# A change to a kernel

A Trainium2 kernel in raw Bass. Each change is traced through the code before it is run; then its result is given, and at the end why.

## The inputs

From the reference program:

~~~python
kernel_name = 'mk_perceiver_d2_seqx_r8_890e76'
~~~

The reference program's inputs, by name, type and shape:

~~~text
x: float32 [32, 64, 256]
ctx_512: float32 [32, 1601, 64]
L0_xattn_Wq: float32 [2048, 256]
L0_xattn_w_kc_q: float32 [16, 128, 192]
L0_xattn_w_kc_kv: float32 [16, 128, 64]
L0_xattn_W_qr: float32 [16, 192, 64]
L0_xattn_W_kr: float32 [16, 64, 64]
L0_xattn_Wo: float32 [256, 2048]
L0_attn_w_qkv: float32 [768, 256]
L0_attn_b_qkv: float32 [768]
L0_attn_w_out: float32 [256, 256]
L0_attn_b_out: float32 [256]
L0_ffn_Wr: float32 [16, 256]
L0_ffn_br: float32 [16]
L0_ffn_W1: float32 [1024, 256]
L0_ffn_W2: float32 [256, 1024]
L1_xattn_Wq: float32 [256, 256]
L1_xattn_Wkv_expand: float32 [512, 64]
L1_xattn_Wout: float32 [256, 256]
L1_attn_Wq: float32 [256, 2048]
L1_attn_bq: float32 [2048]
L1_attn_Wk: float32 [256, 128]
L1_attn_bk: float32 [128]
L1_attn_Wv: float32 [256, 128]
L1_attn_bv: float32 [128]
L1_attn_Wo: float32 [2048, 256]
L1_attn_bo: float32 [256]
L1_ffn_Wr: float32 [256, 8]
L1_ffn_We: float32 [8, 256, 256]
L1_ffn_be: float32 [8, 256]
~~~

## The kernel

This version passes the check below. Parts that the changes do not touch are left out, as marked.

~~~python
from contextlib import ExitStack
import concourse.bass as bass
from concourse import mybir
ALU = mybir.AluOpType
ACT = mybir.ActivationFunctionType
AX = mybir.AxisListType
F32 = mybir.dt.float32
F16 = mybir.dt.float16
I32 = mybir.dt.int32
P = 128
B, S, D = 32, 64, 256
L, DC = 1601, 64
H = 16
TOK = B * S
NT = TOK // P
KT = -(-L // P)
KEYS = KT * P
FULL_P = L // KT
QC = H * S
PAIRS = 2 * (-(-KT // 2))
UNITS = 2 * KT
CH = 416
NCH = KEYS // CH
QT = QC // P
MAXES = QT * NCH
RING = PAIRS // 2
GT = 4
NG = NT // GT
GTOK = GT * P
EPS = 1e-5
def pair_of(u):
    return divmod(u, 2) if u < UNITS - 2 else (PAIRS - 2 + u - (UNITS - 2), 0)
def units_through(k):
    return min(2 * k + 2, UNITS - 2) + max(0, k - (PAIRS - 3))
FIRST_U = 6
LAST_U = 22
SUMS_U, SPREAD_U, OUT_U = 7, 10, 15
def chunks_by(u):
    return 0 if u < FIRST_U else min(MAXES, -(-MAXES * (u - FIRST_U + 1) // (LAST_U - FIRST_U + 1)))
class Steps:
    def __init__(self, engine, sem, base=0):
        self.engine, self.sem, self.base, self.n = engine, sem, base, 0
    def then(self, instruction, passed=None):
        instruction.then_inc(self.sem, 1)
        self.n += 1
        self.engine.wait_ge(self.sem, self.base + self.n)
        if passed:
            self.engine.sem_inc(passed, 1)
LN_STEPS = 14
# ... lines 50 to 67 left out
        last = dve.tensor_scalar(out_tiles[t], x_tiles[t], mv[:, t, 0:1], root[:, t:t + 1], ALU.subtract, ALU.mult)
    return last
def part_one(nc, a, x_res, ident):
    with ExitStack() as ctx:
        def sb(name, shape, dt=F32):
            return ctx.enter_context(nc.sbuf_tensor(name, shape, dt))
        def sem(name):
            return ctx.enter_context(nc.semaphore(name))
        to_query = sb("to_query", [P, 2, H, DC])
        to_out = sb("to_out", [P, H, D])
        y_cols = sb("y_cols", [P, 2, TOK])
        fold(nc, a, x_res, ident, to_query, to_out, y_cols)
        cos = sb("cos", [P, KT, DC])
        sin = sb("sin", [P, KT, DC])
        raw = [sb(f"raw{j}", [P, KT, DC]) for j in range(2)]
        turned = sb("turned", [P, KT, DC])
        product = sb("product", [P, KT, DC])
        kv = [sb(f"kv{j}", [P, KT, 2, DC]) for j in range(2)]
        k_high = [sb(f"k_high{j}", [P, KEYS], F16) for j in range(2)]
        k_low = [sb(f"k_low{j}", [P, KEYS], F16) for j in range(2)]
        q_both = [sb(f"q_both{j}", [P, H, S], F16) for j in range(2)]
        q_shift = [sb(f"q_shift{j}", [P, H, S], F16) for j in range(2)]
        q_hi = sb("q_hi", [P, H // 2, P], F16)
        q_lo = sb("q_lo", [P, H // 2, P], F16)
        ident16 = sb("ident16", [P, P], F16)
        pick = sb("pick", [P, QT, QT])
        unpick = sb("unpick", [P, QT, P])
# ... lines 95 to 97 left out
        probs = [sb(f"probs{r}", [P, 2, 512]) for r in range(RING)]
# ... lines 99 to 102 left out
        s_bank = [ctx.enter_context(nc.psum_tensor(f"s_bank{k}", [P, 512], F32)) for k in range(2)]
        m_bank = [ctx.enter_context(nc.psum_tensor(f"m_bank{k}", [P, 512], F32)) for k in range(2)]
        v_bank = [ctx.enter_context(nc.psum_tensor(f"v_bank{k}", [P, 512], F32)) for k in range(2)]
        w_bank = [ctx.enter_context(nc.psum_tensor(f"w_bank{k}", [P, 512], F32)) for k in range(2)]
        consts_in = sem("consts_in")
        keys_in = [sem(f"keys_in{j}") for j in range(2)]
        rope_products = sem("rope_products")
        rope_done = sem("rope_done")
# ... lines 111 to 113 left out
        query_low = sem("query_low")
        stacked = sem("stacked")
        turned_ready = sem("turned_ready")
        key_high = sem("key_high")
        key_low = sem("key_low")
# ... lines 119 to 124 left out
        score_ready = sem("score_ready")
        exp_done = sem("exp_done")
        value_done = sem("value_done")
        held_done = sem("held_done")
        sum_added = sem("sum_added")
        sum_ready = sem("sum_ready")
        inverted = sem("inverted")
        spread_ready = sem("spread_ready")
        doubled = sem("doubled")
        norm_done = sem("norm_done")
        out_ready = sem("out_ready")
        x_added = sem("x_added")
        block = ctx.enter_context(nc.Block())
        def walk(engine, first, step):
            first()
            step(0, True, False)
            with engine.Fori(1, NT - 1) as i:
                step(i, False, False)
            step(NT - 1, False, True)
        @block.sync
        def _(sp):
            sp.dma_start(cos[:, :, :], a["cos"]).then_inc(consts_in, 16)
            sp.dma_start(sin[:, :, :], a["sin"]).then_inc(consts_in, 16)
            sp.dma_start(ident16[:, :], a["ident16"]).then_inc(consts_in, 16)
            sp.dma_start(pick[:, :, :], a["pick"]).then_inc(consts_in, 16)
            sp.dma_start(unpick[:, :, :], a["unpick"]).then_inc(consts_in, 16)
            for j in range(2):
                sp.dma_start(k_low[j][DC:P, :], a["k_rows"]).then_inc(consts_in, 16)
                sp.dma_start(q_shift[j][DC:P, :, :], a["q_rows"]).then_inc(consts_in, 16)
            def load(b, j):
                src = a["ctx"][bass.ds(b, 1), :, :].rearrange("a l d -> (a l) d")
                sp.dma_start(raw[j][0:FULL_P, :, :], src[0:FULL_P * KT, :].rearrange("(p t) d -> p t d", t=KT)).then_inc(keys_in[j], 16)
                sp.dma_start(raw[j][FULL_P:P, :, :], src[L - (P - FULL_P) * KT:L, :].rearrange("(p t) d -> p t d", t=KT)).then_inc(keys_in[j], 16)
            def first():
                load(0, 0)
                load(1, 1)
            def step(i, is_first, is_last):
                for j in range(2):
                    if not is_last:
                        sp.wait_ge(rope_done, 2 * i + j + 1)
                        load(2 * i + j + 2, j)
            walk(sp, first, step)
        @block.gpsimd
        def _(pool):
            def step(i, is_first, is_last):
                for j in range(2):
                    b = 2 * i + j
                    done = PAIRS * b
                    for k in range(2, PAIRS):
                        tp, half = divmod(k, 2)
                        pool.wait_ge(exp_done, UNITS * b + units_through(k))
                        if tp == 1:
                            if not is_first:
                                pool.wait_ge(sum_ready, b - 1)
                            op = pool.tensor_tensor(sums[j][:, half, :, :], probs[half][:, :, :], probs[k % RING][:, :, :], ALU.add)
                        else:
                            pool.wait_ge(sum_added, done + k - 3)
                            w = 2 if 2 * tp + 1 < KT else 1
                            op = pool.tensor_tensor(sums[j][:, half, 0:w, :], sums[j][:, half, 0:w, :], probs[k % RING][:, 0:w, :], ALU.add)
                        op.then_inc(sum_added, 1)
                        if k >= PAIRS - 2:
                            pool.wait_ge(sum_added, done + (PAIRS - 3 if half == 0 else PAIRS - 1))
                            pool.tensor_tensor(sums[j][:, half, 0, :], sums[j][:, half, 0, :], sums[j][:, half, 1, :], ALU.add).then_inc(sum_added, 1)
            walk(pool, lambda: None, step)
        @block.scalar
        def _(act):
            def query_copy(tile):
                for piece in range(2):
                    act.wait_ge(query_ready, 2 * tile + piece + 1)
                    if not (isinstance(tile, int) and tile == 0):
                        act.wait_ge(stacked, 2 * tile)
                    act.activation(q_hi[:, 4 * piece:4 * piece + 4, :].rearrange("p a t -> p (a t)"), w_bank[piece][:, :], ACT.Copy).then_inc(query_high, 1)
            def key_copy(b, j, n):
                w = min(4 * P, KEYS - 512 * n)
                act.wait_ge(turned_ready, 4 * b + n + 1)
                act.activation(k_high[j][:, 512 * n:512 * n + w], w_bank[n % 2][:, 0:w], ACT.Copy).then_inc(key_high, 1)
            def double(b, j):
                act.wait_ge(rope_done, b + 1)
                act.activation(kv[j][:, :, 1, :], kv[j][:, :, 0, :], ACT.Copy).then_inc(doubled, 1)
            def shift_copy(b, j):
                for c in range(2):
                    act.wait_ge(shift_ready, 2 * b + c + 1)
                    act.activation(q_shift[j][DC:DC + 2, 8 * c:8 * c + 8, :].rearrange("p h s -> p (h s)"), w_bank[c][0:2, :], ACT.Copy).then_inc(shift_placed, 1)
            def first():
                act.wait_ge(consts_in, 16 * 9)
                query_copy(0)
                double(0, 0)
                for n in range(4):
                    key_copy(0, 0, n)
                shift_copy(0, 0)
            def step(i, is_first, is_last):
                for j in range(2):
                    b = 2 * i + j
                    ahead = not (is_last and j == 1)
                    for u in range(UNITS):
                        k, t2 = pair_of(u)
                        act.wait_ge(score_ready, UNITS * b + u + 1)
                        if t2 == 0 and not (is_first and j == 0 and k < RING):
                            act.wait_ge(value_done, PAIRS * b + k - RING + 1)
                            kk = k - RING
                            bb = b
                            if kk < 0:
                                kk, bb = kk + PAIRS, b - 1
                            done = kk + 1 if kk < 2 else (kk if kk == PAIRS - 1 else kk - 1)
                            act.wait_ge(sum_added, PAIRS * bb + done)
                        act.activation(probs[k % RING][:, t2, :], s_bank[u % 2][:, :], ACT.Exp).then_inc(exp_done, 1)
                        if ahead:
                            if j == 1 and u == 1:
                                query_copy(i + 1)
                            if u == 1:
                                double(b + 1, 1 - j)
                            if u == 24:
                                shift_copy(b + 1, 1 - j)
                            if u in (3, 4, 5, 6):
                                key_copy(b + 1, 1 - j, u - 3)
                    for half in range(2):
                        act.wait_ge(value_done, PAIRS * (b + 1))
                        if not (is_first and j == 0):
                            act.wait_ge(norm_done, 2 * b)
                        act.activation(held[:, half, :], v_bank[half][:, :], ACT.Copy).then_inc(held_done, 1)
            walk(act, first, step)
        @block.vector
        def _(dve):
            def rope(b, j):
                dve.wait_ge(keys_in[j], 32 * ((b - j) // 2 + 1) if isinstance(b, int) else 16 * (b - j) + 32)
                if not (isinstance(b, int) and b < 2):
                    dve.wait_ge(value_done, PAIRS * (b - 1))
                dve.tensor_tensor(product[:, :, :], raw[j][:, :, :], cos[:, :, :], ALU.mult).then_inc(rope_products, 1)
                dve.tensor_tensor(turned[:, :, 0:32], raw[j][:, :, 32:64], sin[:, :, 0:32], ALU.mult).then_inc(rope_products, 1)
                dve.tensor_tensor(turned[:, :, 32:64], raw[j][:, :, 0:32], sin[:, :, 32:64], ALU.mult).then_inc(rope_products, 1)
                dve.wait_ge(rope_products, 3 * b + 3)
                dve.tensor_tensor(kv[j][:, :, 0, :], product[:, :, :], turned[:, :, :], ALU.add).then_inc(rope_done, 1)
            def query_lows(tile):
                for piece in range(2):
                    dve.wait_ge(query_high, 2 * tile + piece + 1)
                    hi = q_hi[:, 4 * piece:4 * piece + 4, :].rearrange("p a t -> p (a t)")
                    lo = q_lo[:, 4 * piece:4 * piece + 4, :].rearrange("p a t -> p (a t)")
                    dve.tensor_tensor(lo, w_bank[piece][:, :], hi, ALU.subtract).then_inc(query_low, 1)
            def stack(b, j):
                dve.wait_ge(query_low, 2 * (b // 2) + 2 if isinstance(b, int) else b - j + 2)
                for e in range(2):
                    src = slice(DC * e, DC * e + DC)
                    dve.tensor_copy(q_both[j][0:DC, e::2, :], q_hi[src, :, S * j:S * j + S])
                    dve.tensor_copy(q_shift[j][0:DC, e::2, :], q_hi[src, :, S * j:S * j + S])
                    last = dve.tensor_copy(q_both[j][DC:P, e::2, :], q_lo[src, :, S * j:S * j + S])
                last.then_inc(stacked, 1)
            def key_lows(b, j):
                for n in range(4):
                    w = min(4 * P, KEYS - 512 * n)
                    dve.wait_ge(key_high, 4 * b + n + 1)
                    dve.tensor_tensor(k_low[j][0:DC, 512 * n:512 * n + w], w_bank[n % 2][0:DC, 0:w], k_high[j][0:DC, 512 * n:512 * n + w], ALU.subtract).then_inc(key_low, 1)
            def chunk(b, n):
                dve.wait_ge(chunk_ready, MAXES * b + n + 1)
                dve.tensor_reduce(maxes[:, n // NCH, n % NCH:n % NCH + 1], m_bank[n % 2][:, 0:CH], AX.X, ALU.max).then_inc(chunk_max, 1)
            def shift(b):
                dve.wait_ge(chunk_max, MAXES * (b + 1))
                dve.tensor_reduce(neg_max[:, :], maxes[:, :, :], AX.X, ALU.max, negate=True).then_inc(max_steps, 1)
                dve.wait_ge(max_steps, 2 * b + 1)
                dve.tensor_copy(neg_max2[:, :, 0], neg_max[:, :]).then_inc(max_steps, 1)
                dve.wait_ge(max_steps, 2 * b + 2)
                dve.tensor_tensor(neg_max2[:, :, 1], neg_max[:, :], neg_max2[:, :, 0], ALU.subtract).then_inc(shift_known, 1)
            def invert(b):
                dve.wait_ge(sum_ready, b + 1)
                dve.reciprocal(inv[0:QT, :], w_bank[0][0:QT, 0:P]).then_inc(inverted, 1)
            def normalise(b, j, half, tile):
                dve.wait_ge(spread_ready, 2 * b + half + 1)
                dve.wait_ge(held_done, 2 * b + half + 1)
                if j == 0 and not (isinstance(b, int) and b == 0) and half == 0:
                    dve.wait_ge(out_ready, tile)
                dve.tensor_tensor(mixed[:, 8 * half:8 * half + 8, j, :], held[:, half, :].rearrange("p (h s) -> p h s", h=8),
                                  w_bank[half][:, :].rearrange("p (h s) -> p h s", h=8), ALU.mult).then_inc(norm_done, 1)
            def add_out(tile):
                dve.wait_ge(out_ready, tile + 1)
                xt = x_res[:, bass.ds(tile, 1), :].rearrange("p a d -> p (a d)")
                dve.tensor_tensor(xt, w_bank[0][:, 0:D], xt, ALU.add).then_inc(x_added, 1)
            def first():
                dve.memset(inv[:, :], 0.0).then_inc(const_made, 1)
                dve.wait_ge(consts_in, 16 * 9)
                rope(0, 0)
                query_lows(0)
                stack(0, 0)
                key_lows(0, 0)
                for n in range(MAXES):
                    chunk(0, n)
                shift(0)
            def step(i, is_first, is_last):
                for j in range(2):
                    b = 2 * i + j
                    ahead = not (is_last and j == 1)
                    behind = not (is_first and j == 0)
                    if ahead:
                        rope(b + 1, 1 - j)
                        if j == 1:
                            query_lows(i + 1)
                        stack(b + 1, 1 - j)
                        key_lows(b + 1, 1 - j)
                    for u in range(UNITS):
                        if ahead:
                            for n in range(chunks_by(u - 1), chunks_by(u)):
                                chunk(b + 1, n)
                        if behind and u == SUMS_U:
                            invert(b - 1)
                        if behind and u in (SPREAD_U, SPREAD_U + 1):
                            normalise(b - 1, 1 - j, u - SPREAD_U, i)
                        if u == OUT_U and j == 0 and not is_first:
                            add_out(i - 1)
                    if ahead:
                        shift(b + 1)
            walk(dve, first, step)
            invert(B - 1)
            for half in range(2):
                normalise(B - 1, 1, half, NT - 1)
            add_out(NT - 1)
        @block.tensor
        def _(pe):
            def queries(tile, after):
                for piece in range(2):
                    after(piece)
                    for pair in range(4):
                        for c in range(2):
                            h = 8 * piece + 2 * pair
                            last = pe.matmul(w_bank[piece][:, P * pair:P * pair + P],
                                             to_query[:, c, h:h + 2, :].rearrange("p h d -> p (h d)"),
                                             y_cols[:, c, bass.ds(tile * P, P)], start=(c == 0), stop=(c == 1))
                    last.then_inc(query_ready, 1)
            def turn_keys(b, j, n):
                for t in range(4 * n, min(4 * n + 4, KT)):
                    last = pe.transpose(w_bank[n % 2][:, P * (t % 4):P * (t % 4) + P],
                                        kv[j][:, t, :, :].rearrange("p a d -> p (a d)"), ident[:, :])
                last.then_inc(turned_ready, 1)
            def chunk(b, j, n, first_batch=False):
                if n >= 2:
                    pe.wait_ge(chunk_max, MAXES * b + n - 1)
                elif not first_batch:
                    pe.wait_ge(chunk_max, MAXES * b + n - 1)
                g, c = divmod(n, NCH)
                pe.matmul(m_bank[n % 2][:, 0:CH], q_both[j][:, 2 * g:2 * g + 2, :].rearrange("p h s -> p (h s)"),
                          k_high[j][:, CH * c:CH * c + CH], start=True, stop=True).then_inc(chunk_ready, 1)
            def shift_rows(b, j):
                pe.wait_ge(shift_known, b + 1)
                for c in range(2):
                    for g in range(4 * c, 4 * c + 4):
                        last = pe.matmul(w_bank[c][0:2, P * (g % 4):P * (g % 4) + P], neg_max2[:, g, :], ident16[:, :], start=True, stop=True)
                    last.then_inc(shift_ready, 1)
            def score(b, j, u):
                k, t2 = pair_of(u)
                tp, half = divmod(k, 2)
                t = 2 * tp + t2
                keys = slice(P * t, P * t + P)
                cols = slice(8 * half, 8 * half + 8)
                pe.matmul(s_bank[u % 2][:, :], k_high[j][:, keys], q_both[j][:, cols, :].rearrange("p h s -> p (h s)"), start=True, stop=False)
                pe.matmul(s_bank[u % 2][:, :], k_low[j][:, keys], q_shift[j][:, cols, :].rearrange("p h s -> p (h s)"), start=False, stop=True).then_inc(score_ready, 1)
            def values(b, j, k):
                tp, half = divmod(k, 2)
                for t2 in range(2):
                    t = 2 * tp + t2
                    if t < KT:
                        last = pe.matmul(v_bank[half][DC * t2:DC * t2 + DC, :], kv[j][:, t, 0, :], probs[k % RING][:, t2, :],
                                         start=(tp == 0), stop=(t + 2 >= KT))
                last.then_inc(value_done, 1)
            def add_keys(b, j):
                pe.wait_ge(sum_added, PAIRS * (b + 1))
                for g in range(QT):
                    last = pe.matmul(w_bank[0][0:QT, 0:P], pick[:, g, :], sums[j][:, g // 4, 0, P * (g % 4):P * (g % 4) + P], start=(g == 0), stop=(g == QT - 1))
                last.then_inc(sum_ready, 1)
            def spread_inverse(b, half):
                pe.wait_ge(inverted, b + 1)
                for g in range(4):
                    last = pe.matmul(w_bank[half][:, P * g:P * g + P], unpick[:, 4 * half + g, :], inv[:, :], start=True, stop=True)
                last.then_inc(spread_ready, 1)
            def project(tile):
                pe.wait_ge(norm_done, 4 * tile + 4)
                for h in range(H):
                    last = pe.matmul(w_bank[0][:, 0:D], mixed[:, h, :, :].rearrange("p j s -> p (j s)"), to_out[:, h, :], start=(h == 0), stop=(h == H - 1))
                last.then_inc(out_ready, 1)
            def first():
                pe.wait_ge(consts_in, 16 * 9)
                queries(0, lambda piece: None)
                pe.wait_ge(doubled, 1)
                for n in range(4):
                    if n < 2:
                        pe.wait_ge(query_low, n + 1)
                    else:
                        pe.wait_ge(key_low, n - 1)
                    turn_keys(0, 0, n)
                pe.wait_ge(key_high, 4)
                pe.wait_ge(stacked, 1)
                for n in range(MAXES):
                    chunk(0, 0, n, first_batch=True)
                pe.wait_ge(key_low, 4)
                shift_rows(0, 0)
                pe.wait_ge(const_made, 1)
            def step(i, is_first, is_last):
                for j in range(2):
                    b = 2 * i + j
                    nb = b + 1
                    ahead = not (is_last and j == 1)
                    behind = not (is_first and j == 0)
                    pe.wait_ge(shift_placed, 2 * b + 2)
                    for u in range(UNITS):
                        if not (is_first and j == 0 and u < 2):
                            pe.wait_ge(exp_done, UNITS * b + u - 1)
                        score(b, j, u)
                        k = pair_of(u)[0]
                        if (u < UNITS - 2 and u % 2 == 1 and k >= 1) or u >= UNITS - 2:
                            pe.wait_ge(exp_done, UNITS * b + units_through(k - 1))
                            if k - 1 < 2 and behind:
                                pe.wait_ge(held_done, 2 * b)
                            values(b, j, k - 1)
                        if ahead and j == 1 and u == 0:
                            queries(i + 1, lambda piece: None)
                        if ahead and u in (2, 3, 4, 5):
                            n = u - 2
                            if n == 0:
                                pe.wait_ge(doubled, nb + 1)
                            if n < 2:
                                if j == 1:
                                    pe.wait_ge(query_low, 2 * (i + 1) + n + 1)
                            else:
                                pe.wait_ge(key_low, 4 * nb + n - 1)
                            turn_keys(nb, 1 - j, n)
                        if behind and u == SUMS_U:
                            if ahead:
                                pe.wait_ge(key_low, 4 * nb + 3)
                            add_keys(b - 1, 1 - j)
                        if behind and u in (SPREAD_U, SPREAD_U + 1):
                            if ahead:
                                pe.wait_ge(key_low, 4 * nb + 4)
                            spread_inverse(b - 1, u - SPREAD_U)
                        if ahead and u == FIRST_U:
                            pe.wait_ge(key_low, 4 * nb + 4)
                            pe.wait_ge(stacked, nb + 1)
                        if ahead:
                            for n in range(chunks_by(u - 1), chunks_by(u)):
                                chunk(nb, 1 - j, n)
                        if u == OUT_U and j == 0 and not is_first:
                            project(i - 1)
                        if ahead and u == 24:
                            if j == 0 and not is_first:
                                pe.wait_ge(x_added, i)
                            elif behind:
                                pe.wait_ge(norm_done, 2 * b)
                            shift_rows(nb, 1 - j)
                    pe.wait_ge(exp_done, UNITS * (b + 1))
                    values(b, j, PAIRS - 1)
            walk(pe, first, step)
# ... lines 471 to 475 left out
def fold(nc, a, x_res, ident, to_query, to_out, y_cols):
    HG = 8
    with ExitStack() as ctx:
        def sb(name, shape, dt=F32):
            return ctx.enter_context(nc.sbuf_tensor(name, shape, dt))
        def sem(name):
            return ctx.enter_context(nc.semaphore(name))
# ... lines 483 to 496 left out
        bank = [ctx.enter_context(nc.psum_tensor(f"fold_bank{k}", [P, 512], F32)) for k in range(8)]
# ... lines 498 to 510 left out
        FB = 4
        @block.sync
        def _(sp):
            sp.dma_start(ident[:, :], a["ident"]).then_inc(x_in, 16)
            sp.dma_start(x_res[:, :, :], a["x"].rearrange("(t p) d -> p t d", p=P)).then_inc(x_in, 16)
            for dst, name in ((wqr[:, :, :], "wqr"), (wkr[:, :, :], "wkr"), (wkc[:, :, :, :], "wkc"), (wq[:, :, :], "wq"),
                              (wkv[:, :, 0, :], "wkv"), (wkv[:, :, 1, :], "wkv"), (wo[:, :, :], "wo")):
                sp.dma_start(dst, a[name]).then_inc(weights_in, 16)
        @block.tensor
        def _(pe):
            pe.wait_ge(weights_in, 16 * 7)
            n = 0
            def begin():
                if n >= FB:
                    pe.wait_ge(job_copied, n - FB + 1)
                return bank[n % FB]
            for c in range(2):
                for g in range(2):
                    out = begin()
                    for h in range(HG):
                        last = pe.matmul(out[0:96, DC * h:DC * h + DC], wqr[:, HG * g + h, 96 * c:96 * c + 96], wkr[:, HG * g + h, :], start=True, stop=True)
                    last.then_inc(job_ready, 1)
                    n += 1
            for g in range(2):
                out = begin()
                pe.wait_ge(job_copied, 4)
                for h in range(HG):
                    for c in range(2):
                        last = pe.matmul(out[:, DC * h:DC * h + DC], wkc[:, c, HG * g + h, :], qr_kr[:, c, HG * g + h, :], start=(c == 0), stop=(c == 1))
                last.then_inc(job_ready, 1)
                n += 1
            for c in range(2):
                for g in range(2):
                    out = begin()
                    pe.wait_ge(job_copied, 6)
                    for h in range(HG):
                        last = pe.matmul(out[:, DC * h:DC * h + DC], wq[:, HG * g + h, P * c:P * c + P], kc_kr[:, HG * g + h, :], start=True, stop=True)
                    last.then_inc(job_ready, 1)
                    n += 1
            for g in range(HG):
                out = begin()
                for h in range(2):
                    last = pe.matmul(out[:, D * h:D * h + D], wkv[:, 2 * g + h, :, :].rearrange("p a d -> p (a d)"), wo[:, 2 * g + h, :], start=True, stop=True)
                last.then_inc(job_ready, 1)
                n += 1
            pe.wait_ge(x_in, 32)
            for g in range(NG):
                pe.wait_ge(rows_ready, g + 1)
                for c in range(2):
                    if g >= 2:
                        pe.wait_ge(cols_copied, 2 * (g - 2) + c + 1)
                    out = bank[FB + (2 * g + c) % 4]
                    for t in range(GT):
                        last = pe.transpose(out[:, P * t:P * t + P], y[:, g % 2, t, P * c:P * c + P], ident[:, :])
                    last.then_inc(cols_ready, 1)
        @block.scalar
        def _(act):
            for n, dst in enumerate(dests):
                act.wait_ge(job_ready, n + 1)
                src = bank[n % FB][0:dst.shape[0], :]
                act.activation(dst, src.rearrange("p (h d) -> p h d", d=dst.shape[-1]), ACT.Copy).then_inc(job_copied, 1)
            for g in range(NG):
                for c in range(2):
                    act.wait_ge(cols_ready, 2 * g + c + 1)
                    act.activation(y_cols[:, c, GTOK * g:GTOK * g + GTOK], bank[FB + (2 * g + c) % 4][:, :], ACT.Copy).then_inc(cols_copied, 1)
        @block.vector
        def _(dve):
            dve.wait_ge(x_in, 32)
            for g in range(NG):
                if g >= 2:
                    dve.wait_ge(cols_ready, 2 * (g - 1))
                steps = Steps(dve, ln_steps, LN_STEPS * g)
                last = layernorm_rows(dve, steps, [x_res[:, GT * g + t, :] for t in range(GT)], [y[:, g % 2, t, :] for t in range(GT)],
                                      stats, mv, half_var, root, work)
                assert steps.n == LN_STEPS
                last.then_inc(rows_ready, 1)
# ... lines 587 to 589 left out
HF = 1024
HC = HF // P
HD = D // H
HPC = P // HD
PV = 2 * HD + 2
SM = GT * 2
RANK_STEPS = 5
ATT_STEPS = 4
GATE_STEPS = 6
# ... lines 599 to 607 left out
def part_two(nc, a, out_dram, x_res, ident):
    with ExitStack() as ctx:
        def sb(name, shape, dt=F32):
            return ctx.enter_context(nc.sbuf_tensor(name, shape, dt))
        def sem(name):
            return ctx.enter_context(nc.semaphore(name))
# ... lines 614 to 635 left out
        bank = [ctx.enter_context(nc.psum_tensor(f"bank{k}", [P, 512], F32)) for k in range(8)]
# ... lines 637 to 747 left out
        SCALE = [float(D) ** -0.5, 1.0 / P]
        def x_tile(g, t):
            return x_res[:, bass.ds(g * GT + t, 1), :].rearrange("p a d -> p (a d)")
        def x_tiles(g, t, n):
            return x_res[:, bass.ds(g * GT + t, n), :].rearrange("p a d -> p (a d)")
        @block.sync
        def _(sp):
            def load(g):
                sp.dma_start(ctx_first[:, :, :, :], a["ctx_first"][:, bass.ds(g * 2 * GT, 2 * GT), :, :]).then_inc(first_in, 16)
            def step(g, ahead):
                if ahead:
                    sp.wait_ge(xv_ready, 4 * g + 4)
                    load(g + 1)
                sp.wait_ge(x_new, LN2 * g + LN2)
                sp.dma_start(out_dram[bass.ds(g * GTOK, GTOK), :].rearrange("(t p) d -> p t d", p=P), x_res[:, bass.ds(g * GT, GT), :]).then_inc(stored, 16)
            sp.dma_start(pair_v[:, :, :, :], a["pair_v"]).then_inc(pair_v_const, 16)
            load(0)
            with sp.Fori(0, NG - 1) as g:
                step(g, True)
            step(NG - 1, False)
            sp.wait_ge(stored, 16 * NG)
        @block.gpsimd
        def _(pool):
            with pool.Fori(0, NG) as g:
                def add_row(s, n):
                    pool.wait_ge(rows_ready, n + 1)
                    pool.sem_inc(pool_passed, 1)
                    rows = x_res[:, bass.ds(g * GT, GT), :]
                    pool.tensor_tensor(rows, rows, att_row[s][:, :].unsqueeze(1).broadcast_to([P, GT, D]), ALU.add).then_inc(bias_added, 1)
                add_row(0, LN2 * g)
                pool.wait_ge(xk1_copied, g + 1)
                pool.tensor_tensor(wide_k[1][:, :, :, :], xk1[:, :].rearrange("p (b s) -> p b s", s=S).unsqueeze(2).broadcast_to([P, 2 * GT, HPC, S]),
                                   head_mask[:, :].unsqueeze(1).unsqueeze(3).broadcast_to([P, 2 * GT, HPC, S]), ALU.mult).then_inc(wide1_done, 1)
                for n in range(SM):
                    pool.wait_ge(xs_max, SM * g + n + 1)
                    pool.tensor_tensor(xs[n % 2][:, :, :], xs[n % 2][:, :, :], xmax[:, n % 2, :].unsqueeze(2).broadcast_to([P, HPC, S]), ALU.subtract).then_inc(xs_shifted, 1)
                add_row(1, LN2 * g + 3)
        @block.scalar
        def _(act):
            with act.Fori(0, NG) as g:
                def cols(n):
                    act.wait_ge(cols_ready, 2 * n + 1)
                    act.activation(yt[:, 0, :], bank[0][:, :], ACT.Copy).then_inc(cols_by_act, 1)
                def attention(s, n):
                    cols(LN2 * g + 3 * s)
                    lins = 4 - 2 * s
                    before = 6 * g + 4 * s
                    for c in range(lins):
                        act.wait_ge(lin_ready, before + c + 1)
                        act.activation(lin[:, c, :], bank[2 + c][:, :], ACT.Identity, bias=att_b[s][:, c:c + 1]).then_inc(lin_copied, 1)
                    act.wait_ge(att_steps, ATT_STEPS * n + 3)
                    for t in range(GT):
                        last = act.activation(att_p[:, t, :], masked[:, t, :], ACT.Exp, bias=att_shift[:, t:t + 1], scale=SCALE[s], accum_out=att_sum[:, t:t + 1])
                    last.then_inc(att_exp, 1)
                    act.wait_ge(att_turned, n + 1)
                    act.activation(att_pt[:, :], bank[1][:, :], ACT.Copy).then_inc(att_turned_copied, 1)
                attention(0, 2 * g)
                cols(LN2 * g + 1)
                for c in range(HC):
                    act.wait_ge(hidden_ready, HC * g + c + 1)
                    act.activation(hidden[:, c, :], bank[3 + c % 2][:, :], ACT.Gelu).then_inc(gelu_done, 1)
                    if c == 3:
                        act.wait_ge(keep_turned, g + 1)
                        act.activation(keep_t[:, :], bank[7][0:NB0, :], ACT.Copy).then_inc(keep_copied, 1)
                cols(LN2 * g + 2)
                for c in range(2):
                    act.wait_ge(xq_ready, 2 * g + c + 1)
                    act.activation(xq[:, c, :], bank[2 + c][:, :], ACT.Copy).then_inc(xq_copied, 1)
                act.wait_ge(xk_ready, 2 * g + 2)
                act.activation(xk1[:, :], bank[5][:, :], ACT.Copy).then_inc(xk1_copied, 1)
                for n in range(SM + 1):
                    if n < SM:
                        act.wait_ge(xs_shifted, SM * g + n + 1)
                        act.activation(xp[n % 2][:, :], xs[n % 2][:, :, :].rearrange("p h s -> p (h s)"), ACT.Exp, scale=float(HD) ** -0.5).then_inc(xp_done, 1)
                    if n >= 1:
                        act.wait_ge(xpt_ready, SM * g + n)
                        act.activation(xpt[(n - 1) % 2][:, :, :].rearrange("p a q -> p (a q)"), bank[4 + (n - 1) % 2][:, :], ACT.Copy).then_inc(xpt_copied, 1)
                act.wait_ge(xot_ready, 2 * g + 1)
                act.activation(xot[:, 0, :], bank[0][:, :], ACT.Copy).then_inc(xot_by_act, 1)
                attention(1, 2 * g + 1)
                cols(LN2 * g + 4)
                act.wait_ge(gate_shifted, g + 1)
                act.activation(gate[:, :, :], gate[:, :, :], ACT.Exp).then_inc(gate_exp, 1)
                act.wait_ge(gate_turned, g + 1)
                act.activation(gate_t[:, :], bank[7][0:NE, :], ACT.Copy).then_inc(gate_copied, 1)
        @block.vector
        def _(dve):
            with dve.Fori(0, NG) as g:
                def normalised(n, first=False):
                    if not first:
                        dve.wait_ge(x_new, n)
# ... lines 839 to 874 left out
                for c in range(HC):
                    dve.wait_ge(spread_ready, HC * g + c + 1)
                    dve.wait_ge(gelu_done, HC * g + c + 1)
                    dve.tensor_tensor(hidden[:, c, :], bank[5 + c % 2][:, :], hidden[:, c, :], ALU.mult).then_inc(hidden_masked, 1)
                dve.wait_ge(ffn_ready, g + 1)
                for t, k in enumerate((0, 1, 2, 7)):
# ... lines 881 to 884 left out
                dve.tensor_tensor(wide_k[0][:, :, :, :], bank[4][:, :].rearrange("p (b s) -> p b s", s=S).unsqueeze(2).broadcast_to([P, 2 * GT, HPC, S]),
                                  head_mask[:, :].unsqueeze(1).unsqueeze(3).broadcast_to([P, 2 * GT, HPC, S]), ALU.mult).then_inc(wide0_done, 1)
                for k in range(4):
                    dve.wait_ge(xv_ready, 4 * g + k + 1)
# ... lines 889 to 901 left out
                for n in range(SM):
# ... lines 903 to 905 left out
                    dve.tensor_tensor(xs[n % 2][:, :, :], bank[2 + n % 2][:, :].rearrange("p (h s) -> p h s", s=S),
                                      causal[:, :].unsqueeze(1).broadcast_to([P, HPC, S]), ALU.add).then_inc(xs_masked, 1)
                    dve.wait_ge(xs_masked, SM * g + n + 1)
                    dve.tensor_reduce(xmax[:, n % 2, :], xs[n % 2][:, :, :], AX.X, ALU.max).then_inc(xs_max, 1)
# ... lines 910 to 936 left out
                for t in range(GT):
                    for e in range(NE):
# ... lines 939 to 943 left out
                        dve.scalar_tensor_tensor(out=x_tile(g, t), in0=bank[3 + e // 2][:, D * (e % 2):D * (e % 2) + D], scalar=gate[:, t, e:e + 1],
                                                 in1=x_tile(g, t), op0=ALU.mult, op1=ALU.add).then_inc(expert_added, 1)
                dve.wait_ge(expert_added, GT * NE * (g + 1))
                dve.wait_ge(gate_bias_ready, g + 1)
# ... lines 948 to 951 left out
        def _(pe):
            with pe.Fori(0, NG) as g:
                def tile(t):
                    return slice(P * t, P * t + P)
# ... lines 956 to 997 left out
                def hidden_chunk(c):
                    if c >= 2:
                        pe.wait_ge(gelu_done, HC * g + c - 1)
                    for k in range(2):
                        last = pe.matmul(bank[3 + c % 2][:, :], w1[:, k, P * c:P * c + P], yt[:, k, :], start=(k == 0), stop=(k == 1))
                    last.then_inc(hidden_ready, 1)
                def hidden_out(c):
                    pe.wait_ge(hidden_masked, HC * g + c + 1)
                    for t, k in enumerate((0, 1, 2, 7)):
                        last = pe.matmul(bank[k][:, 0:D], hidden[:, c, tile(t)], w2[:, c, :], start=(c == 0), stop=(c == HC - 1))
                    if c == HC - 1:
                        last.then_inc(ffn_ready, 1)
# ... lines 1010 to 1016 left out
                for c in range(HC):
                    if c >= 2:
                        pe.wait_ge(hidden_masked, HC * g + c - 1)
                    pe.matmul(bank[5 + c % 2][:, :], spread[:, c, :], keep_t[:, :], start=True, stop=True).then_inc(spread_ready, 1)
                    if c + 4 < HC:
                        hidden_chunk(c + 4)
# ... lines 1023 to 1031 left out
                for c in range(2):
                    pe.matmul(bank[4 + c][:, :], x_wk[:, P * c:P * c + P], ctx_first[:, :, 0, :], start=True, stop=True).then_inc(xk_ready, 1)
                for k in range(4):
                    for b2 in range(2):
# ... lines 1036 to 1106 left out
def fold_values(nc, a, bank, att_vo, att_row, loads):
    with ExitStack() as ctx:
        def sb(name, shape, dt=F32):
            return ctx.enter_context(nc.sbuf_tensor(name, shape, dt))
        def sem(name):
            return ctx.enter_context(nc.semaphore(name))
# ... lines 1113 to 1131 left out
        def _(sp):
            for dst, name in own:
                sp.dma_start(dst, a[name]).then_inc(own_in, 16)
            for dst, name in loads:
                sp.dma_start(dst, a[name]).then_inc(weights_in, 16)
            sp.wait_ge(weights_in, 16 * len(loads))
        @block.tensor
        def _(pe):
            pe.wait_ge(own_in, 16 * len(own))
            for c in range(2):
                for k in range(2):
                    last = pe.matmul(bank[0][:, D * c:D * c + D], wv0[:, k, P * c:P * c + P], wo0[:, k, :], start=(k == 0), stop=(k == 1))
            last.then_inc(joined, 1)
            for k in range(2):
                last = pe.matmul(bank[1][:, 0:D], bv0[:, k, :], wo0[:, k, :], start=(k == 0), stop=(k == 1))
            last.then_inc(joined, 1)
            pe.wait_ge(heads_summed, 1)
            for c in range(2):
                last = pe.matmul(bank[2][:, D * c:D * c + D], wv1[:, P * c:P * c + P], wo1_sum[:, :], start=True, stop=True)
            last.then_inc(joined, 1)
            pe.matmul(bank[3][:, 0:D], bv1[:, :], wo1_sum[:, :], start=True, stop=True).then_inc(joined, 1)
        @block.scalar
        def _(act):
            for s in range(2):
                act.wait_ge(joined, 2 * s + 1)
                act.activation(att_vo[s][:, :, :].rearrange("p k d -> p (k d)"), bank[2 * s][:, :], ACT.Copy).then_inc(joined_copied, 1)
        @block.vector
        def _(dve):
            dve.wait_ge(own_in, 16 * len(own))
            dve.tensor_reduce(wo1_sum[:, :], wo1[:, :, :].rearrange("p h d -> p d h"), AX.X, ALU.add).then_inc(heads_summed, 1)
            for s, bo in enumerate((bo0, bo1)):
                dve.wait_ge(joined, 2 * s + 2)
                dve.tensor_tensor(att_row[s][:, :], bank[2 * s + 1][:, 0:D], bo[:, :], ALU.add).then_inc(rows_made, 1)
def bass_perceiver_two_layers(nc, a, out):
    with ExitStack() as ctx:
        x_res = ctx.enter_context(nc.sbuf_tensor("x_res", [P, NT, D], F32))
        ident = ctx.enter_context(nc.sbuf_tensor("ident", [P, P], F32))
        part_one(nc, a, x_res, ident)
        part_two(nc, a, out, x_res, ident)
# ... lines 1171 to 1179 left out
    cos = np.repeat(np.cos(freqs), 2, axis=-1).astype(f)
# ... lines 1181 to 1232 left out
def kernel(**inputs):
# ... lines 1234 to 1239 left out
    for name, v in _layouts({k: _np.asarray(v) for k, v in inputs.items()}).items():
        arrays[f"in_{name}"] = v
        args[name] = nc.dram_tensor(f"in_{name}", v.shape, _mybir.dt.from_np(v.dtype), kind="ExternalInput").ap()
    out = nc.dram_tensor("out", (TOK, D), _mybir.dt.float32, kind="ExternalOutput").ap()
# ... lines 1244 to 1247 left out
~~~

## The check

Each version is built for the chip and then run in the instruction-level simulator with its race detector on. The run must end, and the outputs must be finite and agree with the reference within bounds. A version can fail by a data race, a semaphore race, a deadlock, NaN or inf, wrong values, a read of memory that it has not written, or a refusal by the build. The simulator fills memory that was never written with NaN and refuses most reads of bytes that still belong to an earlier tile.

## Change 1, to the kernel above

~~~diff
--- before.py
+++ after.py
@@ -32,11 +32,13 @@
     return divmod(u, 2) if u < UNITS - 2 else (PAIRS - 2 + u - (UNITS - 2), 0)
 def units_through(k):
     return min(2 * k + 2, UNITS - 2) + max(0, k - (PAIRS - 3))
-FIRST_U = 6
+FIRST_U = (5, 6)
 LAST_U = 22
+TURN_U = (1, 2)
 SUMS_U, SPREAD_U, OUT_U = 7, 10, 15
-def chunks_by(u):
-    return 0 if u < FIRST_U else min(MAXES, -(-MAXES * (u - FIRST_U + 1) // (LAST_U - FIRST_U + 1)))
+SLOTS = [[(u, place) for u in range(FIRST_U[j], LAST_U + 1) for place in range(2) if place == 0 or u % 2 == 1] for j in range(2)]
+def chunks_in(j, u, place):
+    return [n for n in range(MAXES) if SLOTS[j][n * len(SLOTS[j]) // MAXES] == (u, place)]
 class Steps:
     def __init__(self, engine, sem, base=0):
         self.engine, self.sem, self.base, self.n = engine, sem, base, 0
@@ -81,8 +83,8 @@
         sin = sb("sin", [P, KT, DC])
         raw = [sb(f"raw{j}", [P, KT, DC]) for j in range(2)]
         turned = sb("turned", [P, KT, DC])
-        product = sb("product", [P, KT, DC])
-        kv = [sb(f"kv{j}", [P, KT, 2, DC]) for j in range(2)]
+        kv_pair = sb("kv_pair", [P, KT, 2, DC])
+        kv = [sb(f"kv{j}", [P, KT, DC]) for j in range(2)]
         k_high = [sb(f"k_high{j}", [P, KEYS], F16) for j in range(2)]
         k_low = [sb(f"k_low{j}", [P, KEYS], F16) for j in range(2)]
         q_both = [sb(f"q_both{j}", [P, H, S], F16) for j in range(2)]
@@ -131,6 +133,7 @@
         inverted = sem("inverted")
         spread_ready = sem("spread_ready")
         doubled = sem("doubled")
+        kv_filled = sem("kv_filled")
         norm_done = sem("norm_done")
         out_ready = sem("out_ready")
         x_added = sem("x_added")
@@ -200,7 +203,11 @@
                 act.activation(k_high[j][:, 512 * n:512 * n + w], w_bank[n % 2][:, 0:w], ACT.Copy).then_inc(key_high, 1)
             def double(b, j):
                 act.wait_ge(rope_done, b + 1)
-                act.activation(kv[j][:, :, 1, :], kv[j][:, :, 0, :], ACT.Copy).then_inc(doubled, 1)
+                act.activation(kv_pair[:, :, 1, :], kv_pair[:, :, 0, :], ACT.Copy).then_inc(doubled, 1)
+            def fill_kv(b, j, first_use=False):
+                if not first_use:
+                    act.wait_ge(value_done, PAIRS * (b - 1))
+                act.activation(kv[j][:, :, :], kv_pair[:, :, 0, :], ACT.Copy).then_inc(kv_filled, 1)
             def shift_copy(b, j):
                 for c in range(2):
                     act.wait_ge(shift_ready, 2 * b + c + 1)
@@ -209,6 +216,7 @@
                 act.wait_ge(consts_in, 16 * 9)
                 query_copy(0)
                 double(0, 0)
+                fill_kv(0, 0, first_use=True)
                 for n in range(4):
                     key_copy(0, 0, n)
                 shift_copy(0, 0)
@@ -216,6 +224,8 @@
                 for j in range(2):
                     b = 2 * i + j
                     ahead = not (is_last and j == 1)
+                    if ahead:
+                        double(b + 1, 1 - j)
                     for u in range(UNITS):
                         k, t2 = pair_of(u)
                         act.wait_ge(score_ready, UNITS * b + u + 1)
@@ -232,11 +242,11 @@
                             if j == 1 and u == 1:
                                 query_copy(i + 1)
                             if u == 1:
-                                double(b + 1, 1 - j)
+                                fill_kv(b + 1, 1 - j, first_use=is_first and j == 0)
                             if u == 24:
                                 shift_copy(b + 1, 1 - j)
-                            if u in (3, 4, 5, 6):
-                                key_copy(b + 1, 1 - j, u - 3)
+                            if 0 <= u - TURN_U[j] < 4:
+                                key_copy(b + 1, 1 - j, u - TURN_U[j])
                     for half in range(2):
                         act.wait_ge(value_done, PAIRS * (b + 1))
                         if not (is_first and j == 0):
@@ -247,13 +257,14 @@
         def _(dve):
             def rope(b, j):
                 dve.wait_ge(keys_in[j], 32 * ((b - j) // 2 + 1) if isinstance(b, int) else 16 * (b - j) + 32)
-                if not (isinstance(b, int) and b < 2):
-                    dve.wait_ge(value_done, PAIRS * (b - 1))
-                dve.tensor_tensor(product[:, :, :], raw[j][:, :, :], cos[:, :, :], ALU.mult).then_inc(rope_products, 1)
+                if not (isinstance(b, int) and b == 0):
+                    dve.wait_ge(turned_ready, 4 * b)
+                    dve.wait_ge(kv_filled, b)
+                dve.tensor_tensor(kv_pair[:, :, 0, :], raw[j][:, :, :], cos[:, :, :], ALU.mult).then_inc(rope_products, 1)
                 dve.tensor_tensor(turned[:, :, 0:32], raw[j][:, :, 32:64], sin[:, :, 0:32], ALU.mult).then_inc(rope_products, 1)
                 dve.tensor_tensor(turned[:, :, 32:64], raw[j][:, :, 0:32], sin[:, :, 32:64], ALU.mult).then_inc(rope_products, 1)
                 dve.wait_ge(rope_products, 3 * b + 3)
-                dve.tensor_tensor(kv[j][:, :, 0, :], product[:, :, :], turned[:, :, :], ALU.add).then_inc(rope_done, 1)
+                dve.tensor_tensor(kv_pair[:, :, 0, :], kv_pair[:, :, 0, :], turned[:, :, :], ALU.add).then_inc(rope_done, 1)
             def query_lows(tile):
                 for piece in range(2):
                     dve.wait_ge(query_high, 2 * tile + piece + 1)
@@ -261,6 +272,8 @@
                     lo = q_lo[:, 4 * piece:4 * piece + 4, :].rearrange("p a t -> p (a t)")
                     dve.tensor_tensor(lo, w_bank[piece][:, :], hi, ALU.subtract).then_inc(query_low, 1)
             def stack(b, j):
+                if not (isinstance(b, int) and b < 2):
+                    dve.wait_ge(score_ready, UNITS * (b - 1))
                 dve.wait_ge(query_low, 2 * (b // 2) + 2 if isinstance(b, int) else b - j + 2)
                 for e in range(2):
                     src = slice(DC * e, DC * e + DC)
@@ -307,20 +320,20 @@
                 for n in range(MAXES):
                     chunk(0, n)
                 shift(0)
+                rope(1, 1)
             def step(i, is_first, is_last):
                 for j in range(2):
                     b = 2 * i + j
                     ahead = not (is_last and j == 1)
                     behind = not (is_first and j == 0)
                     if ahead:
-                        rope(b + 1, 1 - j)
                         if j == 1:
                             query_lows(i + 1)
                         stack(b + 1, 1 - j)
                         key_lows(b + 1, 1 - j)
                     for u in range(UNITS):
                         if ahead:
-                            for n in range(chunks_by(u - 1), chunks_by(u)):
+                            for n in chunks_in(j, u, 0) + chunks_in(j, u, 1):
                                 chunk(b + 1, n)
                         if behind and u == SUMS_U:
                             invert(b - 1)
@@ -330,6 +343,8 @@
                             add_out(i - 1)
                     if ahead:
                         shift(b + 1)
+                    if not is_last:
+                        rope(b + 2, j)
             walk(dve, first, step)
             invert(B - 1)
             for half in range(2):
@@ -350,7 +365,7 @@
             def turn_keys(b, j, n):
                 for t in range(4 * n, min(4 * n + 4, KT)):
                     last = pe.transpose(w_bank[n % 2][:, P * (t % 4):P * (t % 4) + P],
-                                        kv[j][:, t, :, :].rearrange("p a d -> p (a d)"), ident[:, :])
+                                        kv_pair[:, t, :, :].rearrange("p a d -> p (a d)"), ident[:, :])
                 last.then_inc(turned_ready, 1)
             def chunk(b, j, n, first_batch=False):
                 if n >= 2:
@@ -379,7 +394,7 @@
                 for t2 in range(2):
                     t = 2 * tp + t2
                     if t < KT:
-                        last = pe.matmul(v_bank[half][DC * t2:DC * t2 + DC, :], kv[j][:, t, 0, :], probs[k % RING][:, t2, :],
+                        last = pe.matmul(v_bank[half][DC * t2:DC * t2 + DC, :], kv[j][:, t, :], probs[k % RING][:, t2, :],
                                          start=(tp == 0), stop=(t + 2 >= KT))
                 last.then_inc(value_done, 1)
             def add_keys(b, j):
@@ -425,16 +440,10 @@
                         if not (is_first and j == 0 and u < 2):
                             pe.wait_ge(exp_done, UNITS * b + u - 1)
                         score(b, j, u)
-                        k = pair_of(u)[0]
-                        if (u < UNITS - 2 and u % 2 == 1 and k >= 1) or u >= UNITS - 2:
-                            pe.wait_ge(exp_done, UNITS * b + units_through(k - 1))
-                            if k - 1 < 2 and behind:
-                                pe.wait_ge(held_done, 2 * b)
-                            values(b, j, k - 1)
                         if ahead and j == 1 and u == 0:
                             queries(i + 1, lambda piece: None)
-                        if ahead and u in (2, 3, 4, 5):
-                            n = u - 2
+                        if ahead and 0 <= u - TURN_U[j] < 4:
+                            n = u - TURN_U[j]
                             if n == 0:
                                 pe.wait_ge(doubled, nb + 1)
                             if n < 2:
@@ -443,6 +452,21 @@
                             else:
                                 pe.wait_ge(key_low, 4 * nb + n - 1)
                             turn_keys(nb, 1 - j, n)
+                        if ahead:
+                            for n in chunks_in(j, u, 0):
+                                if n == 0:
+                                    pe.wait_ge(stacked, nb + 1)
+                                if n < NCH:
+                                    pe.wait_ge(key_high, 4 * nb + (CH * (n + 1) - 1) // 512 + 1)
+                                chunk(nb, 1 - j, n)
+                        k = pair_of(u)[0]
+                        if (u < UNITS - 2 and u % 2 == 1 and k >= 1) or u >= UNITS - 2:
+                            pe.wait_ge(exp_done, UNITS * b + units_through(k - 1))
+                            if k - 1 < 2 and behind:
+                                pe.wait_ge(held_done, 2 * b)
+                            if k - 1 == 0:
+                                pe.wait_ge(kv_filled, b + 1)
+                            values(b, j, k - 1)
                         if behind and u == SUMS_U:
                             if ahead:
                                 pe.wait_ge(key_low, 4 * nb + 3)
@@ -451,11 +475,10 @@
                             if ahead:
                                 pe.wait_ge(key_low, 4 * nb + 4)
                             spread_inverse(b - 1, u - SPREAD_U)
-                        if ahead and u == FIRST_U:
-                            pe.wait_ge(key_low, 4 * nb + 4)
-                            pe.wait_ge(stacked, nb + 1)
                         if ahead:
-                            for n in range(chunks_by(u - 1), chunks_by(u)):
+                            for n in chunks_in(j, u, 1):
+                                if n < NCH:
+                                    pe.wait_ge(key_high, 4 * nb + (CH * (n + 1) - 1) // 512 + 1)
                                 chunk(nb, 1 - j, n)
                         if u == OUT_U and j == 0 and not is_first:
                             project(i - 1)
~~~

### Trace

1. The hunks, in the diff's order.
- Constants: `FIRST_U = (5, 6)`, `TURN_U = (1, 2)`; `SLOTS` and `chunks_in` replace `chunks_by`.
- Buffers: `product` goes, `kv_pair` [P,13,2,64] comes, `kv[j]` shrinks to [P,13,64]. Semaphore `kv_filled` is new.
- ACT: `double` works on `kv_pair` and moves before the unit loop; `fill_kv` copies half 0 to `kv[j]`; key copies move to `TURN_U[j]`.
- DVE: `rope` writes `kv_pair`, loses its `value_done` wait, gains `turned_ready` and `kv_filled`, and runs one batch earlier. `stack` gains a `score_ready` wait.
- PE: `turn_keys` reads `kv_pair`, `values` reads the narrow `kv`, `values` follows the turns and first chunks, and chunk waits become `key_high`.

2. Constants: KT=13, UNITS=26, PAIRS=14, NCH=4, MAXES=32. `SLOTS[0]` has 18+9=27 entries and `SLOTS[1]` has 17+8=25. For j=0, chunks 0 and 1 fall in (5,0), 2 in (5,1), 3 in (6,0); chunk 31 is at index 26, (22,0). For j=1, chunk 31 is at index 24, also (22,0). Every n has exactly one slot, in ascending order, and DVE takes place 0 before place 1 as PE does. SBUF falls: -3328 +6656 -6656 bytes per partition.

3. Does each batch get one `rope`, in order? `first` runs 0 and 1; step i runs `rope(b + 2, j)` unless last, so i=0 gives 2 and 3, and i=14 gives 30 and 31. The symbolic key wait is 16*(2i+2)+32 = 32*(i+2), which is load number i+2 of that `raw[j]`. For b'=2 the integer form gives 64. SP loads batch b+2 after `rope_done` b+1. The counts agree, and `rope_products` 3b+3 still matches.

4. Is the single `kv_pair` overwritten too early? Readers of batch b-1 are `double`, `fill_kv` and the transposes. `dve.wait_ge(turned_ready, 4 * b)` covers the transposes, which waited on `doubled`; `dve.wait_ge(kv_filled, b)` covers the fill. At b=1 these are 4 and 1, both reached in `first`. `double` overwrites half 1 only after `rope_done` b+1, which follows the transpose wait. The same chain protects `turned`: the fill came after the previous add's `rope_done`. The in-place add waits for all three products and writes each element it reads. Closed.

5. Can `fill_kv` overwrite a `kv[j]` in use? In batch b it fills batch b+1, whose buffer was used by b-1. Its wait is PAIRS*b, all values through batch b-1. The waiver holds only for batch 1, a first write, as for batch 0. In the other direction, `values(b, j, 0)` waits `kv_filled` b+1, and pairs 1 to 13 follow on PE. Every byte of `kv` is filled before that read.

6. The old `value_done` wait in `rope` also protected later DVE writes. `stack(b+1)` writes `q_both` and `q_shift` last read by scores of batch b-1; the new wait UNITS*b counts exactly those. It is skipped for batches 0 and 1, which write fresh buffers. `key_lows` follows in DVE order and inherits that protection for `k_low`. `neg_max2` is rewritten by `shift(b+1)` only after the chunks of batch b+1, which PE issues after `shift_rows(b)`; the Trainium skill's tensor page says matmuls complete in program order. ACT's `k_high[1-j]` write comes after waiting `score_ready` into batch b, past the scores of b-1.

7. Do earlier turns collide in `w_bank`? At the batch start PE waits `shift_placed` 2b+2, so ACT has read the shift rows; before those rows PE had `x_added` or `norm_done`, so DVE readers were finished. With j=0 both banks are then free at u=1. With j=1, `queries` fills both at u=0 and turns 0 and 1 wait `query_low` 2(i+1)+n+1, the last reader of each. Turns 2 and 3 wait `key_low` 4nb+1 and 4nb+2. At u=7 `add_keys` writes bank 0 after `key_low` 4nb+3, meaning turn 2's reader is done; turn 3 lies in bank 1. `spread_inverse` waits for 4nb+4. Closed.

8. The removed block at `FIRST_U` waited `key_low` 4nb+4 and `stacked`. A chunk reads only `q_both` and `k_high`. `stacked` now comes at n=0, always in place 0. The `key_high` formula gives 1, 2, 3, 4 for n=0..3, matching key ends 415, 831, 1247, 1663. In which batch is `key_low` 4nb+4 not waited for at all? In batch 0, where `behind` is False. There `shift_rows(1)` at u=24 waits `shift_known` 2. DVE issued `key_lows(1)` before that shift, and the skill calls the Vector queue strict FIFO. More firmly, the DRAIN described there holds an op's start until the previous pipe empties, so the last shift instruction finishes after the earlier lows. That covers both `w_bank` reuse and `k_low[1]`, since batch 1's scores come later on PE. The passing `stack` likewise signals several copies with its last one's increment.

9. Does the new order lock up? Batch b: ACT's `double(b+1)` needs `rope(b+1)`, issued at the end of DVE's batch b-1. That rope needs `turned_ready` 4(b+1) and `kv_filled` b+1, both produced in the first units of b-1, and keys loaded after `rope_done` b. No item belongs to batch b. PE's u=1 wait on `doubled` therefore ends.
Inside the batch with j=0: copy 0 comes at ACT u=1, its low follows on DVE, turn 2 at u=3 gets its `key_low`; copy 3 is at u=4, before chunk 3 at u=6. With j=1 all is one unit later, and `query_copy` at u=1 feeds turn 0 at u=2. Each copy follows an exp whose score PE issued before that turn.

10. DVE does both places of unit u before `invert` or `normalise`. At u=7 PE issues `add_keys` before the place 1 chunk, with no wait on `invert`. At u=11 `spread_inverse` needs only `inverted`, given after u=7. At u=15 `project` needs norms from u=10 and 11, and `add_out` follows the chunks. Moving `values` later in a unit leaves the exp ring satisfied: pair k waits for pair k-7. At the last j=1 no `ahead` work exists on any engine.

11. Operand checks: `fill_kv` is an ACT copy SBUF to SBUF; the transpose input is [P,128] fp32 as before; the values operand is [P,64]. Bank writes stay within 512 columns. `m_bank` reuse keeps its `chunk_max` n-1 wait. The left-out declaration lines show nothing that decides here.

12. No fault stands. The riskiest access is `rope` writing the single `kv_pair` ahead of time, closed by `dve.wait_ge(turned_ready, 4 * b)` with `dve.wait_ge(kv_filled, b)`. Next is batch 0's missing `key_low` wait, closed by `shift_known`. The forecast is a pass.

Verdict before the run: it passes the check (chance of passing: 88 in 100).

### Result

The version passed the check.

## Why change 1 passed

A near version failed with a data race:

~~~text
RaceCondition: Single-core race (core 0)
WRITE(q_both1) without proper synchronization with prior op READ(q_both1) which is PE instruction #492, but this WRITE is only synchronized with PE instructions through #487.
Prior Instruction I-3159 :  PE Matmult wait:S[exp_done]>=49 out=[dt.float32@s_bank0_set:[[512, 128], [1, 512]]] in=[dt.float16@q_both1_set:[[1024, 128], [1, 512]], dt.float16@k_high1_set+1536:[[1664, 128], [1, 128]]] start_tensor_calc=True stop_tensor_calc=False tile_size=(128, 128) tile_position=(0, 0) 
[cut]
~~~

From that version to this one:

~~~diff
--- before.py
+++ after.py
@@ -273,4 +273,6 @@
                     dve.tensor_tensor(lo, w_bank[piece][:, :], hi, ALU.subtract).then_inc(query_low, 1)
             def stack(b, j):
+                if not (isinstance(b, int) and b < 2):
+                    dve.wait_ge(score_ready, UNITS * (b - 1))
                 dve.wait_ge(query_low, 2 * (b // 2) + 2 if isinstance(b, int) else b - j + 2)
                 for e in range(2):
~~~

Replacing the wait in `rope` took `dve.wait_ge(value_done, PAIRS * (b - 1))` off the path before `stack`. In the kernel before the change, that wait held the Vector queue until batch b-2's values were done, with b the argument of `rope` and `stack`. PE issues the last of those after that batch's scores, so `stack` could safely overwrite `q_both[j]` and `q_shift[j]`. The new `turned_ready` and `kv_filled` waits protect `kv_pair` and do not cover those scores.

The near version lacks only `dve.wait_ge(score_ready, UNITS * (b - 1))`. Its message shows the gap. The reader has `exp_done>=49`, which is 26*1+24-1, so batch 1, u=24. `k_high1_set+1536` is key tile 12, and `s_bank0` fits u=24. The writer is likely `stack(3, 1)`, which in batch 2 has only the `query_low` 4 wait left, met since batch 1's query work.

PE #487 is likely the last chunk at u=22. After it come two score matmuls and two value matmuls at u=23, so #492 is the first score matmul at u=24. The added line makes `stack(3, 1)` wait for 26*2=52 scores, all of batches 0 and 1. The rule, from the message, is that a write by another engine needs synchronization that covers every earlier PE read of the bytes it overwrites.

The trace in hindsight. The forecast was right. Step 6 decided it: it saw that `rope`'s old wait also guarded `stack`, and counted UNITS*b for `stack(b+1)`. Step 12 instead ranks `kv_pair` as riskiest.

Step 8 is false in "More firmly, the DRAIN described there holds an op's start": the Vector page says a next op that is not held starts earlier, and calls the DRAIN no data-visibility fence. Step 10 is false in "needs only `inverted`": when `ahead`, `spread_inverse` also follows a `key_low` 4*nb+4 wait. Step 7's "before those rows PE had `x_added` or `norm_done`" does not hold for the shift rows of batches 0 and 1, which have neither wait: `shift_rows(0, 0)` follows `key_low` 4 and `shift_known` 1, and the rows of batch 1 follow `shift_known` 2.

The result settles, for the checker, the batch 0 case without a `key_low` 4nb+4 wait; the chip was not run.

To carry over. When a step is moved earlier on an engine and its wait is replaced, list the later writes on that queue that relied on the old wait, here `stack` on `value_done`, and check that each has a wait covering the last reader of its buffer.
